# A change to a kernel

A Trainium2 kernel in Tile for eight cores. Each change is traced through the code before it is run; then its result is given, and at the end why.

## The inputs

From the reference program:

~~~python
kernel_name = 'mk_conv_seq_d1_conv_nhwc256_r4_6969c6'
~~~

The reference program's inputs, by name, type and shape, before any split over the cores:

~~~text
x: bfloat16 [16, 56, 56, 64]
L0_conv_mask_h: bfloat16 [8, 56, 56]
L0_conv_mask_w: bfloat16 [8, 56, 56]
L0_conv_pos_w: bfloat16 [3, 3, 1, 64]
L0_conv_pos_b: bfloat16 [64]
L0_conv_ln1_g: bfloat16 [64]
L0_conv_ln1_b: bfloat16 [64]
L0_conv_q_w: bfloat16 [64, 64]
L0_conv_q_b: bfloat16 [64]
L0_conv_k_w: bfloat16 [64, 64]
L0_conv_k_b: bfloat16 [64]
L0_conv_v_w: bfloat16 [64, 64]
L0_conv_v_b: bfloat16 [64]
L0_conv_lepe_w: bfloat16 [5, 5, 1, 64]
L0_conv_lepe_b: bfloat16 [64]
L0_conv_out_w: bfloat16 [64, 64]
L0_conv_out_b: bfloat16 [64]
L0_conv_ln2_g: bfloat16 [64]
L0_conv_ln2_b: bfloat16 [64]
L0_conv_fc1_w: bfloat16 [64, 256]
L0_conv_fc1_b: bfloat16 [256]
L0_conv_fc2_w: bfloat16 [256, 64]
L0_conv_fc2_b: bfloat16 [64]
~~~

## The kernel

This version passes the check below. Lines that stand in the diff are not repeated here, as marked.

~~~python
from concourse import mybir, bass
from concourse.libnrt import PhysicalAddress, get_dma_mask_from_physical, logical_to_physical_core_id
from concourse.kernels.custom_comms.operand import DstId, remote_transfer
AF = mybir.ActivationFunctionType
ALU = mybir.AluOpType
AX = mybir.AxisListType
BF = mybir.dt.bfloat16
F32 = mybir.dt.float32
H = 56
NH = 8
CH = 8
NCH = 7
TOK = CH * H
EPS = 1e-6
SCALE = 8 ** -0.5
LN_SHIFT = 10.0
RANKS = 8
def to_rank0(node_id_4, logical):
    phys = lambda lg: logical_to_physical_core_id(lg, node_id_4, trn_type="TRN2")
    me = logical % RANKS
    dst = phys(logical - me)
    masks = [get_dma_mask_from_physical(phys(logical - me + r), dst) for r in range(RANKS)]
    return me, dst, masks[me], sum(bin(m).count("1") for m in masks)
def input_shard_spec():
    return {"x": (("core_a", "core_b", "hbm"), None, None, None)}
def kernel(tc, ins, outs):
    nc = tc.nc
    g = lambda n: ins["L0_conv_" + n][tuple(slice(None) for _ in ins["L0_conv_" + n].shape)]
    out = outs[0]
    mm = nc.tensor.matmul
    V = nc.vector
    S = nc.scalar
    P_ = nc.gpsimd
    E_ = mybir.EngineType
    with (
        tc.sbuf_pool(name="cst", bufs=1) as cst,
        tc.sbuf_pool(name="big", bufs=1) as big,
# ... lines 38 to 44 stand in the diff
        xt = big.tile([112, 56, 64], BF, name="xt")
        xsrc = ins["x"][:, :, :, :].rearrange("b h w c -> (b h) w c")
        nc.sync.dma_start(out=xt[:, 0:28, :], in_=xsrc[:, 0:28, :])
        nc.sync.dma_start(out=xt[:, 28:56, :], in_=xsrc[:, 28:56, :])
        vrow = {}
        def ld(tile_, base, names, eng):
            r = 0
            for n in names:
                src = g(n)
                if n in ("pos_w", "lepe_w"):
                    src, cnt = src.rearrange("a b o c -> (a b o) c"), (9 if n == "pos_w" else 25)
                elif n == "fc1_b":
                    src, cnt = src.rearrange("(m f) -> m f", m=4), 4
                else:
                    src, cnt = src[None, :], 1
                eng.dma_start(out=tile_[r:r + cnt, 0, :], in_=src)
                vrow[n] = base + r
# ... lines 62 to 78 stand in the diff
                         pattern=[[-1, 128]], channel_multiplier=1)
        V.memset(mq[32:64], 0.0)
# ... lines 81 to 92 stand in the diff
            hv = hm[32 * k:32 * k + 32, :]
            P_.affine_select(out=hv, in_=hv, compare_op=ALU.is_ge, fill=0.0, base=0,
                             pattern=[[-8, 4]], channel_multiplier=1)
            P_.affine_select(out=hv, in_=hv, compare_op=ALU.is_ge, fill=0.0, base=7,
                             pattern=[[8, 4]], channel_multiplier=-1)
        attcm = tc.sbuf_pool(name="att", bufs=1)
        att = attcm.__enter__()
        kt = att.tile([128, 64, 64], BF, name="kt")
        qe = att.tile([128, 4, 56, 56], BF, name="qe")
# ... lines 102 to 108 stand in the diff
        for t in vp:
            for sl in (t[:, 0:2, :], t[:, 58:60, :], t[:, 2:58, 0:1], t[:, 2:58, 29:30]):
                P_.memset(sl, 0.0)
        P_.memset(kt[:, 0:56, 56:64], 0.0)
        P_.memset(kt[:, 56:64, :], 0.0)
        P_.memset(eq[:, :, :, 56:64], 0.0)
        P_.memset(vs[0][:].rearrange("p a b -> p (a b)").bitcast(F32), 0.0)
        P_.memset(dwl[:].rearrange("p a b c d -> p (a b c d)").bitcast(F32), 0.0)
# ... lines 117 to 129 stand in the diff
            V.tensor_copy(tile_[:, 1, :], tile_[:, 0, :])
            pv = msp.tile([128, 48], F32, name="pv", tag="ms")
            mm(pv[:, 0:n], lhsT=tile_[:], rhs=ident[0:n, 0:n], start=True, stop=True)
            V.tensor_copy(vec[:, base:base + n], pv[:, 0:n])
            V.tensor_copy(vecb[:, base:base + n], pv[:, 0:n])
        for t in xp:
            for sl in (t[:, 0:1, :], t[:, 57:58, :], t[:, 1:57, 0:1], t[:, 1:57, 29:30]):
                V.memset(sl, 0.0)
        dwp = cst.tile([128, 2, 2, 3, 64], BF, name="dwp")
        V.memset(dwp[:].rearrange("p a b c d -> p (a b c d)").bitcast(F32), 0.0)
        avg = cst.tile([128, 128], BF, name="avg")
        V.memset(avg[:], 0.0)
        V.memset(avg[0:64, 0:64], 1.0 / 64)
        V.memset(avg[64:128, 64:128], 1.0 / 64)
        od = cst.tile([128, 2, 2, 2, 8], BF, name="od")
        V.memset(od[:], 0.0)
        for n2 in range(2):
            V.memset(od[0:64, n2, 0, n2, :], 1.0)
            V.memset(od[64:128, n2, 1, n2, :], 1.0)
        eps_t = cst.tile([128, 1], F32, name="eps_t")
        V.memset(eps_t[:], EPS)
        shift_t = cst.tile([128, 1], F32, name="shift_t")
# ... lines 152 to 162 stand in the diff
            V.tensor_copy(rid[64 * p:64 * p + 64, p, :], iid[64 * p:64 * p + 64, :])
        cen = cst.tile([128, 128], BF, name="cen")
        V.tensor_tensor(cen[:], ident[:], avg[:], ALU.subtract)
        id2 = cst.tile([64, 2, 64], BF, name="id2")
        V.tensor_copy(id2[:, 0, :], ident[0:64, 0:64])
        V.tensor_copy(id2[:, 1, :], ident[0:64, 0:64])
        identp = cst.tile([128, 4, 2, 16], BF, name="identp")
        V.tensor_copy(identp[:], ident[:].rearrange("p (i j r) -> p j i r", i=2, j=4))
        def diag(eng, dst, a, K, dx, base):
            hs = slice(64 * a, 64 * a + 64)
            src = vecb[hs, base:base + K * K].rearrange("p (y x) -> p y x", y=K)[:, :, dx:dx + 1]
            eng.tensor_tensor(dst, iid[hs].unsqueeze(1).to_broadcast([64, K, 64]),
                              src.to_broadcast([64, K, 64]), ALU.mult)
        warmup(14)
        vecprep(rows0, 10, 0)
        for p in range(2):
            for dx in range(3):
                wpos = p + dx - 1
                pair, a = wpos // 2, wpos % 2
# ... lines 182 to 198 stand in the diff
        fb = cst.tile([128, 8], F32, name="fb")
        def dense1():
            vecprep(rows1, 5, 10)
            pw = msp.tile([128, 192], F32, name="pw", tag="ms")
            mm(pw[:], lhsT=id2[:], rhs=w64[:], start=True, stop=True)
            V.tensor_copy(wraw[:, 0:3, :], pw[:].rearrange("p (a b) -> p a b", a=3))
            V.tensor_scalar(wgt[:, 0:3, :], wraw[:, 0:3, :], vc("ln1_g"), None, ALU.mult)
        def dense2():
            pwc = msp.tile([128, 3, 64], F32, name="pwc", tag="ms")
            mm(pwc[:], lhsT=cen[:], rhs=wgt[:, 0:3, :], start=True, stop=True)
            pb = msp.tile([128, 8], F32, name="pb", tag="ms")
            for i in range(2):
                hs = slice(64 * i, 64 * i + 64)
                for k in range(3):
                    mm(pb[hs, k:k + 1], lhsT=wraw[hs, k, :], rhs=vcb("ln1_b")[hs], start=True, stop=True)
            for i in range(2):
                hs = slice(64 * i, 64 * i + 64)
                V.tensor_copy(qbd[hs, hs], pwc[hs, 0, :])
                V.tensor_scalar(kbd[hs, hs], pwc[hs, 1, :], SCALE, None, ALU.mult)
            V.tensor_copy(vg[:], pwc[:, 2, :])
            V.tensor_tensor(fb[:, 0:3], pb[:, 0:3], vec[:, vrow["q_b"]:vrow["q_b"] + 3], ALU.add)
            V.tensor_scalar(fb[:, 1:2], fb[:, 1:2], SCALE, None, ALU.mult)
        mmax = cst.tile([128, 8], F32, name="mmax")
        msub = cst.tile([128, 8, 56], F32, name="msub")
        et = [cst.tile([128, 8, 56], BF, name=f"et{ax}") for ax in range(2)]
        def mask1():
            V.tensor_reduce(mmax[:], mq[:], axis=AX.X, op=ALU.max)
            V.tensor_tensor(msub[:], mq[:], mmax[:].unsqueeze(2).to_broadcast([128, 8, 56]), ALU.subtract)
            S.activation(eq[:, :, 0, 0:56], msub[:], AF.Exp)
            V.tensor_copy(eq[:, :, 1, 0:56], eq[:, :, 0, 0:56])
        def mask2(ax):
            pe_ = msp.tile([128, 8, 56], F32, name="pe", tag="ms")
            hs = slice(64 * ax, 64 * ax + 56)
# ... lines 232 to 243 stand in the diff
                    pair, a = wpos // 2, wpos % 2
                    diag(P_, dwl[64 * a:64 * a + 64, p, pair + 1], a, 5, dx, vrow["lepe_w"])
        def late1():
            pw = ptp.tile([128, 320], F32, name="pw", tag="pt")
            mm(pw[:], lhsT=id2[:], rhs=w64l[:], start=True, stop=True)
            V.tensor_copy(wraw[:, 3:8, :], pw[:].rearrange("p (a b) -> p a b", a=5))
            V.tensor_scalar(wgt[:, 3:7, :], wraw[:, 4:8, :], vc("ln2_g"), None, ALU.mult)
# ... lines 251 to 267 stand in the diff
            mm(po[:, 0:1], lhsT=obd[:], rhs=kvb[:], start=True, stop=True)
# ... lines 269 to 278 stand in the diff
        xh2 = big.tile([128, 56, 56], BF, name="xh2")
        st = {}
        def stats_c(src, key):
            pc = msp.tile([128, TOK], F32, name="pc", tag="ms")
            mm(pc[:], lhsT=cen[:], rhs=src, start=True, stop=True)
            sq = wk.tile([128, TOK], BF, name="sq", bufs=3)
            S.activation(sq[:], pc[:], AF.Square)
            st["sq", key] = sq
        def stats_v(key):
            pvv = msp.tile([128, TOK], F32, name="pvv", tag="ms")
            mm(pvv[:], lhsT=avg[:], rhs=st["sq", key][:], start=True, stop=True)
            lv = wk.tile([128, TOK], F32, name="lv")
            S.activation(lv[:], pvv[:], AF.Ln, bias=eps_t[:])
            rs = wk.tile([128, TOK], BF, name="rs", bufs=3)
            S.activation(rs[:], lv[:], AF.Exp, scale=-0.5)
            st["rs", key] = rs
        x1f = lambda c: x1[:, CH * c:CH * c + CH, :].rearrange("p h w -> p (h w)")
        def a_conv(c, p):
            r0 = CH * c
            if p == 0:
                st["px", c] = msp.tile([128, 2, CH, 28], F32, name="px", tag="ms")
            px = st["px", c]
            mats = []
            for s in range(2):
                pair = s - 1 if p == 0 else s
                for dy in range(3):
                    mats.append((dwp[:, p, s, dy, :], dy, pair))
            mats.append((rid[:, p, :], 1, 0))
            for k, (wt, dy, pair) in enumerate(mats):
                for i in range(2):
                    mm(px[64 * i:64 * i + 64, p], lhsT=wt,
                       rhs=xp[i][:, r0 + dy:r0 + dy + CH, 1 + pair:29 + pair],
                       start=(k == 0), stop=(k == len(mats) - 1))
        def a_x1(c):
            x1v = x1[:, CH * c:CH * c + CH, :].rearrange("p h (w a) -> p a h w", a=2)
            V.tensor_scalar(x1v, st["px", c][:], vc("pos_b"), None, ALU.add)
        def a_norm(c):
            xh = wk.tile([128, CH, 56], BF, name="xh")
            V.tensor_tensor(xh[:].rearrange("p h w -> p (h w)"), x1f(c), st["rs", c][:], ALU.mult)
            st["xh", c] = xh
# ... lines 319 to 332 stand in the diff
        def a_v(c):
            r0 = CH * c
            xh = st["xh", c]
            pv_ = msp.tile([128, CH, 64], F32, name="pv_", tag="ms")
            for rr in range(CH):
# ... lines 338 to 351 stand in the diff
                hs = slice(64 * i, 64 * i + 56)
                for n2 in range(2):
                    o_ = vst[hs, :, 128 * n2:128 * n2 + 128].rearrange("p r (j y) -> p r j y", j=4)
# ... lines 355 to 361 stand in the diff
                for hf in range(2):
                    for im in range(2):
                        ps_ = slice(64 * im + 32 * hf, 64 * im + 32 * hf + 32)
                        if ax == 0:
                            lhsT, rhs = kt[ps_, r, :], qe[ps_, :, r, :]
                        else:
                            lhsT, rhs = kt[ps_, :, r], qe[ps_, :, :, r]
                        mm(lg[64 * im:64 * im + 64, hf, 224 * rr:224 * rr + 224], lhsT=lhsT, rhs=rhs,
# ... lines 370 to 391 stand in the diff
            S.activation(ls[:], nd[:, 1], AF.Ln, scale=float(2.718281828459045 ** -LN_SHIFT))
            rr_ = wk.tile([128, 4, 56], F32, name="rr")
# ... lines 394 to 412 stand in the diff
                            yield "step"
        filler = lepe_steps()
        def fill(n):
            for _ in range(n):
                if next(filler, "gap") == "gap":
                    return
        identv = ident[:].rearrange("p (j i r) -> p i j r", j=4, i=2)
        def h_v(c):
            pt = ptp.tile([128, CH, 64], F32, name="pt", tag="pt")
# ... lines 422 to 430 stand in the diff
        def t1a(c):
            w0 = CH * c
            pp_ = msp.tile([128, CH, 56], F32, name="pp_", tag="ms")
            mm(pp_[:], lhsT=operm[:], rhs=ot[:, w0:w0 + CH, :], start=True, stop=False)
            mm(pp_[:], lhsT=obd[:], rhs=lep[:, w0:w0 + CH, :], start=False, stop=True)
# ... lines 436 to 448 stand in the diff
                a_norm(c0)
            if ok(c2):
                a_conv(c2, 0)
            if ok(c0):
                a_qk(c0)
            if ok(c1):
                stats_v(c1)
            if ok(c2):
                a_conv(c2, 1)
            if ok(c0):
                a_qe(c0, (0, 1))
            if ok(c2):
                a_x1(c2)
# ... lines 462 to 529 stand in the diff
                t1d(t - 3)
            if 0 <= t - 1 < NCH:
                stats_c(x2f(t - 1), ("t", t - 1))
# ... lines 533 to 614 stand in the diff
~~~

## The check

Each version is built for the chip and then run in the instruction-level simulator with its race detector on. The run must end, and the outputs must be finite and agree with the reference within bounds. A version can fail by a data race, a semaphore race, a deadlock, NaN or inf, wrong values, a read of memory that it has not written, or a refusal by the build. The simulator fills memory that was never written with NaN and refuses most reads of bytes that still belong to an earlier tile. Tile gives a tile its slot at its first write; tiles of one tag take their slots in the order in which the code first writes them, while other ready work may be reordered; a deadlock over slots is found when the kernel is built.

## Change 1, to the kernel above

~~~diff
--- before.py
+++ after.py
@@ -38,7 +38,9 @@
         tc.sbuf_pool(name="wk", bufs=2) as wk,
         tc.sbuf_pool(name="pp", bufs=4) as ppool,
     ):
-        apcm = tc.psum_pool(name="ap", bufs=8)
+        lgcm = tc.psum_pool(name="lg", bufs=2)
+        lgp = lgcm.__enter__()
+        apcm = tc.psum_pool(name="ap", bufs=4)
         msp = apcm.__enter__()
         mansched = tc.manual_schedule(engines={E_.PE, E_.Activation, E_.DVE})
         mansched.__enter__()
@@ -62,17 +64,14 @@
                 r += cnt
         rows0 = cst.tile([10, 2, 64], BF, name="rows0")
         rows1 = cst.tile([5, 2, 64], BF, name="rows1")
-        rows2 = cst.tile([33, 2, 64], BF, name="rows2")
+        rows2 = cst.tile([34, 2, 64], BF, name="rows2")
         w64 = cst.tile([64, 3, 64], BF, name="w64")
         w64l = cst.tile([64, 5, 64], BF, name="w64l")
         mq = cst.tile([128, 8, 56], BF, name="mq")
-        w2s = cst.tile([128, 4, 64], BF, name="w2s")
-        f2row = cst.tile([1, 64], BF, name="f2row")
+        w2s = cst.tile([128, 2, 64], BF, name="w2s")
         ld(rows0, 0, ["pos_w", "pos_b"], S)
         ld(rows1, 10, ["ln1_g", "ln1_b", "q_b", "k_b", "v_b"], S)
         S.preload_act_table_set("natural_log_exp_and_others")
-        for i, n in enumerate(["q_w", "k_w", "v_w"]):
-            nc.sync.dma_start(out=w64[:, i, :], in_=g(n)[:, :])
         ident = cst.tile([128, 128], BF, name="ident")
         V.memset(ident[:], 1.0)
         P_.affine_select(out=ident[:], in_=ident[:], compare_op=ALU.is_equal, fill=0.0, base=0,
@@ -81,12 +80,12 @@
         V.memset(mq[96:128], 0.0)
         nc.sync.dma_start(out=mq[0:56], in_=g("mask_w").rearrange("n q k -> q n k"))
         nc.sync.dma_start(out=mq[64:120], in_=g("mask_h").rearrange("n q k -> q n k"))
-        ld(rows2, 15, ["lepe_w", "lepe_b", "out_b", "ln2_g", "ln2_b", "fc1_b"], nc.sync)
+        for i, n in enumerate(["q_w", "k_w", "v_w"]):
+            nc.sync.dma_start(out=w64[:, i, :], in_=g(n)[:, :])
+        ld(rows2, 15, ["lepe_w", "lepe_b", "out_b", "ln2_g", "ln2_b", "fc1_b", "fc2_b"], nc.sync)
         nc.sync.dma_start(out=w64l[:, 0, :], in_=g("out_w")[:, :])
         nc.sync.dma_start(out=w64l[:, 1:5, :], in_=g("fc1_w").rearrange("c (m f) -> c m f", m=4))
-        for i in range(2):
-            nc.sync.dma_start(out=w2s[64 * i:64 * i + 64], in_=g("fc2_w").rearrange("(m f) c -> f m c", m=4))
-        nc.sync.dma_start(out=f2row[:], in_=g("fc2_b")[None, :])
+        nc.sync.dma_start(out=w2s[:], in_=g("fc2_w").rearrange("(m f) c -> f m c", m=2))
         hm = cst.tile([128, 4], F32, name="hm")
         P_.memset(hm[:], 1.0)
         for k in range(4):
@@ -102,7 +101,7 @@
         eq = cst.tile([128, 8, 2, 64], BF, name="eq")
         dwl = cst.tile([128, 2, 3, 5, 64], BF, name="dwl")
         obd = cst.tile([128, 128], BF, name="obd")
-        f1bd = cst.tile([128, 4, 128], BF, name="f1bd")
+        f1 = cst.tile([128, 2, 128], BF, name="f1")
         xp = [big.tile([128, 58, 30], BF, name=f"xp{i}") for i in range(2)]
         vp = [big.tile([128, 60, 30], BF, name=f"vp{i}") for i in range(2)]
         vs = [att.tile([128, CH, 272], BF, name=f"vs{i}") for i in range(NCH)]
@@ -117,13 +116,12 @@
         for t in vs[1:]:
             P_.memset(t[:].rearrange("p a b -> p (a b)").bitcast(F32), 0.0)
         P_.memset(obd[:], 0.0)
-        P_.memset(f1bd[:], 0.0)
         warm = msp.tile([128, 4, 128], F32, name="warm", tag="ms")
         def warmup(n):
             for k in range(n):
                 mm(warm[:, k % 4], lhsT=ident[:], rhs=ident[:], start=True, stop=True)
-        vec = cst.tile([128, 48], F32, name="vec")
-        vecb = cst.tile([128, 48], BF, name="vecb")
+        vec = cst.tile([128, 49], F32, name="vec")
+        vecb = cst.tile([128, 49], BF, name="vecb")
         vc = lambda n, k=0: vec[:, vrow[n] + k:vrow[n] + k + 1]
         vcb = lambda n, k=0: vecb[:, vrow[n] + k:vrow[n] + k + 1]
         def vecprep(tile_, n, base):
@@ -152,11 +150,9 @@
         V.memset(shift_t[:], -LN_SHIFT)
         qbd = cst.tile([128, 128], BF, name="qbd")
         kbd = cst.tile([128, 128], BF, name="kbd")
-        ones1 = cst.tile([1, 128], BF, name="ones1")
         rid = cst.tile([128, 2, 64], BF, name="rid")
         for t in (qbd, kbd, rid):
             V.memset(t[:], 0.0)
-        V.memset(ones1[:], 1.0)
         iid = cst.tile([128, 64], BF, name="iid")
         V.tensor_tensor(iid[:], ident[:, 0:64], ident[:, 64:128], ALU.add)
         for p in range(2):
@@ -182,17 +178,6 @@
                 s = pair + 1 if p == 0 else pair
                 diag(V, dwp[64 * a:64 * a + 64, p, s], a, 3, dx, vrow["pos_w"])
         warmup(16)
-        for q in range(7):
-            ps = msp.tile([128, 4, 2, 56], F32, name="ms", tag="ms")
-            for k in range(4):
-                w2 = 4 * q + k
-                mm(ps[:, k], lhsT=xt[:, 2 * w2:2 * w2 + 2, :], rhs=ident[0:112, 0:112], start=True, stop=True)
-            for i in range(2):
-                o_ = xp[i][:, 1:57, 1 + 4 * q:5 + 4 * q].rearrange("p h w -> p w h")
-                if i == 0:
-                    V.tensor_copy(o_, ps[:, :, i, :])
-                else:
-                    S.copy(o_, ps[:, :, i, :])
         wraw = cst.tile([128, 8, 64], BF, name="wraw")
         wgt = cst.tile([128, 7, 64], BF, name="wgt")
         vg = cst.tile([128, 64], BF, name="vg")
@@ -232,12 +217,27 @@
             for n in range(8):
                 mm(pe_[:, n], lhsT=eq[hs, n], rhs=ident[hs, hs], start=True, stop=True)
             V.tensor_copy(et[ax][:], pe_[:])
+        mask1()
+        for q in range(7):
+            ps = msp.tile([128, 4, 2, 56], F32, name="ms", tag="ms")
+            for k in range(4):
+                w2 = 4 * q + k
+                mm(ps[:, k], lhsT=xt[:, 2 * w2:2 * w2 + 2, :], rhs=ident[0:112, 0:112], start=True, stop=True)
+            for i in range(2):
+                o_ = xp[i][:, 1:57, 1 + 4 * q:5 + 4 * q].rearrange("p h w -> p w h")
+                if i == 0 and q < 4:
+                    V.tensor_copy(o_, ps[:, :, i, :])
+                else:
+                    S.copy(o_, ps[:, :, i, :])
+            if q == 3:
+                dense1()
+            if q == 6:
+                dense2()
         kvb = cst.tile([128, 1], BF, name="kvb")
         ob = cst.tile([128, 1], F32, name="ob")
         operm = cst.tile([128, 128], BF, name="operm")
-        f2b = cst.tile([128, 64], F32, name="f2b")
         def late0():
-            vecprep(rows2, 33, 15)
+            vecprep(rows2, 34, 15)
             for p in range(2):
                 for dx in range(5):
                     wpos = p + dx - 2
@@ -251,17 +251,19 @@
         def late2():
             pwc = ptp.tile([128, 4, 64], F32, name="pwc", tag="pt")
             mm(pwc[:], lhsT=cen[:], rhs=wgt[:, 3:7, :], start=True, stop=True)
+            V.tensor_copy(f1[:].rearrange("p m f -> p (m f)"), pwc[:].rearrange("p a b -> p (a b)"))
             for i in range(2):
                 hs = slice(64 * i, 64 * i + 64)
                 V.tensor_copy(obd[hs, hs], wraw[hs, 3, :])
-                V.tensor_copy(f1bd[hs, :, hs], pwc[hs])
         def late3():
-            pb = ptp.tile([128, 8], F32, name="pb", tag="pt")
-            for i in range(2):
-                hs = slice(64 * i, 64 * i + 64)
-                for k in range(4):
-                    mm(pb[hs, k:1 + k], lhsT=wraw[hs, 4 + k, :], rhs=vcb("ln2_b")[hs], start=True, stop=True)
-            V.tensor_tensor(fb[:, 3:7], pb[:, 0:4], vec[:, vrow["fc1_b"]:vrow["fc1_b"] + 4], ALU.add)
+            pb = ptp.tile([128, 2], F32, name="pb", tag="pt")
+            for m in range(2):
+                mm(pb[:, m:m + 1], lhsT=wraw[0:64, 4 + 2 * m:6 + 2 * m, :].rearrange("p a b -> p (a b)"),
+                   rhs=vcb("ln2_b")[0:64], start=True, stop=True)
+            r = vrow["fc1_b"]
+            for h in range(2):
+                hs = slice(64 * h, 64 * h + 64)
+                V.tensor_tensor(fb[hs, 3:5], pb[hs, :], vec[hs, r + h:r + h + 3:2], ALU.add)
             V.tensor_copy(kvb[:], fb[:, 2:3])
         def late4():
             po = ptp.tile([128, 132], F32, name="po", tag="pt")
@@ -269,10 +271,6 @@
             mm(po[:, 4:132], lhsT=identp[:], rhs=obd[:], start=True, stop=True)
             V.tensor_tensor(ob[:], po[:, 0:1], vc("out_b"), ALU.add)
             V.tensor_copy(operm[:], po[:, 4:132])
-        def late5():
-            pf = ptp.tile([128, 64], F32, name="pf", tag="pt")
-            mm(pf[:], lhsT=ones1[:], rhs=f2row[:], start=True, stop=True)
-            V.tensor_copy(f2b[:], pf[:])
         x1 = big.tile([128, 56, 56], BF, name="x1")
         vw = big.tile([128, 56, 56], BF, name="vw")
         x2 = big.tile([128, 56, 56], BF, name="x2")
@@ -319,14 +317,14 @@
         def a_qk(c):
             r0 = CH * c
             xhf = st["xh", c][:].rearrange("p h w -> p (h w)")
-            pq = msp.tile([128, TOK], F32, name="pq", tag="ms")
-            mm(pq[:], lhsT=qbd[:], rhs=xhf, start=True, stop=True)
+            lg = lgp.tile([128, 2, 512], F32, name="lg")
+            pq, pk = lg[:, 0, 0:TOK], lg[:, 1, 0:TOK]
+            mm(pq, lhsT=qbd[:], rhs=xhf, start=True, stop=True)
             qb_ = wk.tile([128, CH, 56], BF, name="qb")
-            V.tensor_scalar(qb_[:].rearrange("p h w -> p (h w)"), pq[:], fb[:, 0:1], None, ALU.add)
+            V.tensor_scalar(qb_[:].rearrange("p h w -> p (h w)"), pq, fb[:, 0:1], None, ALU.add)
             st["qb", c] = qb_
-            pk = msp.tile([128, CH, 56], F32, name="pk", tag="ms")
-            mm(pk[:], lhsT=kbd[:], rhs=xhf, start=True, stop=True)
-            S.activation(kt[:, r0:r0 + CH, 0:56], pk[:], AF.Identity, bias=fb[:, 1:2])
+            mm(pk, lhsT=kbd[:], rhs=xhf, start=True, stop=True)
+            V.tensor_scalar(kt[:, r0:r0 + CH, 0:56], pk.rearrange("p (h w) -> p h w", h=CH), fb[:, 1:2], None, ALU.add)
         def a_qe(c, ns):
             for n in ns:
                 V.tensor_scalar(qe[:, n, CH * c:CH * c + CH, :], st["qb", c][:], hm[:, n:n + 1], None, ALU.mult)
@@ -338,14 +336,14 @@
                 for i in range(2):
                     hs = slice(64 * i, 64 * i + 64)
                     mm(pv_[64 * i:64 * i + 56, rr], lhsT=xh[hs, rr, :], rhs=vg[hs, :], start=True, stop=True)
-            pvps = []
+            pvp = msp.tile([128, 2, CH, 28], F32, name="pvp", tag="ms")
             for i in range(2):
                 hs = slice(64 * i, 64 * i + 64)
-                pvp = msp.tile([128, CH, 28], F32, name="pvp", tag="ms")
                 for a in range(2):
-                    mm(pvp[64 * a:64 * a + 64], lhsT=vg[hs, :],
+                    mm(pvp[64 * a:64 * a + 64, i], lhsT=vg[hs, :],
                        rhs=xh[hs].rearrange("p h (w a) -> p a h w", a=2)[:, a], start=True, stop=True)
-                S.activation(vp[i][:, 2 + r0:2 + r0 + CH, 1:29], pvp[:], AF.Identity, bias=fb[:, 2:3])
+            for i in range(2):
+                S.activation(vp[i][:, 2 + r0:2 + r0 + CH, 1:29], pvp[:, i], AF.Identity, bias=fb[:, 2:3])
             vevac(vs[c], pv_, S.copy)
         def vevac(vst, pv_, copy):
             for i in range(2):
@@ -355,7 +353,7 @@
                     o_ = o_[:, :, :, 16 * i + 8 * n2:16 * i + 8 * n2 + 8]
                     i_ = pv_[hs].rearrange("p r (j a d) -> p r j a d", j=4, a=2)[:, :, :, n2]
                     copy(o_, i_)
-        def logits(ax, r0):
+        def logits(ax, r0, p2, pr):
             lg = lgp.tile([128, 2, 512], F32, name="lg")
             for rr in range(2):
                 r = r0 + rr
@@ -370,22 +368,20 @@
                            start=True, stop=True)
             p1 = ppool.tile([128, 2, 448], BF, name="p1", bufs=2)
             S.activation(p1[:], lg[:, :, 0:448], AF.Exp)
-            p2 = ppool.tile([128, 2, 2, 224], BF, name="p2", bufs=6)
             e = et[ax][:].rearrange("p (a n) q -> p a (n q)", a=2).unsqueeze(2).to_broadcast([128, 2, 2, 224])
-            V.tensor_tensor(p2[:], p1[:].rearrange("p a (r x) -> p a r x", r=2), e, ALU.mult)
-            return p2
-        def av(p2, vst, row, nd, pr):
-            for rr in range(2):
+            V.tensor_tensor(p2[:, :, 2 * pr:2 * pr + 2, :], p1[:].rearrange("p a (r x) -> p a r x", r=2), e, ALU.mult)
+        def av(p2, vst, row, nd):
+            for rr in range(4):
                 for n2 in range(2):
                     for j in range(4):
                         x0 = 56 * (2 * (j % 2) + n2)
-                        mm(nd[32 * j:32 * j + 32, 0, 2 * pr + rr, :],
+                        mm(nd[32 * j:32 * j + 32, 0, rr, :],
                            lhsT=vst[:, row + rr, 128 * n2 + 32 * j:128 * n2 + 32 * j + 32],
                            rhs=p2[:, j // 2, rr, x0:x0 + 56], start=(n2 == 0), stop=(n2 == 1))
             for n2 in range(2):
                 for j in range(4):
                     x0 = 56 * (2 * (j % 2) + n2)
-                    mm(nd[32 * j:32 * j + 32, 1, 2 * pr:2 * pr + 2, :], lhsT=od[:, n2],
+                    mm(nd[32 * j:32 * j + 32, 1, :, :], lhsT=od[:, n2],
                        rhs=p2[:, j // 2, :, x0:x0 + 56], start=(n2 == 0), stop=(n2 == 1))
         def normalize(nd, dst):
             ls = wk.tile([128, 4, 56], F32, name="ls")
@@ -394,19 +390,19 @@
             S.activation(rr_[:], ls[:], AF.Exp, scale=-1.0, bias=shift_t[:])
             V.tensor_tensor(dst, nd[:, 0], rr_[:], ALU.mult)
         def lepe_steps():
-            for c in range(NCH):
-                pl = plp.tile([128, 2, 56, 4], F32, name="pl")
+            for c in range(4):
                 for p in range(2):
+                    pl = plp.tile([128, 56, 7], F32, name="pl")
                     for k in range(15):
                         s, dy = divmod(k, 5)
                         for i in range(2):
                             for b in range(2):
-                                mm(pl[64 * i + 32 * b:64 * i + 32 * b + 32, p],
+                                mm(pl[64 * i + 32 * b:64 * i + 32 * b + 32],
                                    lhsT=dwl[:, p, s, dy, 32 * b:32 * b + 32],
-                                   rhs=vp[i][:, dy:dy + 56, s + 4 * c:s + 4 * c + 4],
+                                   rhs=vp[i][:, dy:dy + 56, s + 7 * c:s + 7 * c + 7],
                                    start=(k == 0), stop=(k == 14))
-                        if p == 1 and k == 14:
-                            V.tensor_scalar(lep[:, CH * c:CH * c + CH, :].rearrange("p (w a) h -> p a h w", a=2),
+                        if k == 14:
+                            V.tensor_scalar(lep[:, 14 * c + p:14 * c + 14:2, :].rearrange("p w h -> p h w"),
                                             pl[:], vc("lepe_b"), None, ALU.add)
                             yield "gap"
                         else:
@@ -422,9 +418,7 @@
             for k in range(CH):
                 w = CH * c + k
                 for i in range(2):
-                    for b, n in ((0, 32), (1, 24)):
-                        o0 = 64 * i + 32 * b
-                        mm(pt[o0:o0 + n, k], lhsT=vw[:, w, 32 * b:32 * b + n], rhs=identv[:, i], start=True, stop=True)
+                    mm(pt[64 * i:64 * i + 56, k], lhsT=vw[:, w, :], rhs=identv[:, i], start=True, stop=True)
             vevac(vs[c], pt, V.tensor_copy)
         ot = big.tile([128, 56, 56], BF, name="ot")
         x2f = lambda c: x2[:, CH * c:CH * c + CH, :].rearrange("p w h -> p (w h)")
@@ -436,13 +430,11 @@
             V.scalar_tensor_tensor(x2[:, w0:w0 + CH, :], pp_[:], ob[:, 0:1],
                                    x1[:, :, w0:w0 + CH].rearrange("p h w -> p w h"), ALU.add, ALU.add)
         def t1d(c):
-            V.tensor_tensor(xh2[:, CH * c:CH * c + CH, :].rearrange("p w h -> p (w h)"), x2f(c), st["rs", "t", c][:], ALU.mult)
+            V.tensor_tensor(xh2[:, CH * c:CH * c + CH, :].rearrange("p w h -> p (w h)"), x2f(c), st["rs", ("t", c)][:], ALU.mult)
         lep = big.tile([128, 56, 56], BF, name="lep")
         for t in range(NCH + 2):
             c2, c1, c0 = t, t - 1, t - 2
             ok = lambda c: 0 <= c < NCH
-            if t == 1:
-                dense2()
             if ok(c1):
                 stats_c(x1f(c1), c1)
             if ok(c0):
@@ -462,68 +454,52 @@
             if ok(c0):
                 a_v(c0)
                 a_qe(c0, (2, 3))
-            if t == 0:
-                dense1()
-            if t == 1:
-                mask1()
             if t in (2, 3):
                 mask2(t - 2)
             if t == 4:
                 late0()
         apcm.__exit__(None, None, None)
-        lgcm = tc.psum_pool(name="lg", bufs=2, reuse_waits="tile")
-        lgp = lgcm.__enter__()
         ndcm = tc.psum_pool(name="nd", bufs=2, reuse_waits="tile")
         ndp = ndcm.__enter__()
         plcm = tc.psum_pool(name="pl", bufs=1, reuse_waits="tile")
         plp = plcm.__enter__()
         ptcm = tc.psum_pool(name="pt", bufs=1, reuse_waits="tile")
         ptp = ptcm.__enter__()
-        late = [late1, late2, late3, late4, late5]
-        NP = 4 * NCH
-        p2s, nds = {}, {}
-        def do_av(n):
-            ax, m = divmod(n, NP)
-            c, pr = divmod(m, 4)
-            if pr % 2 == 0:
-                nds[n] = ndp.tile([128, 2, 4, 56], F32, name="nd")
-            nd = nds[n - pr % 2]
-            av(p2s.pop(n), vs[c], 2 * pr, nd, pr % 2)
-            if pr % 2 == 1:
-                if ax == 0:
-                    h0 = CH * c + 4 * (pr // 2)
-                    dst = vw[:, :, h0:h0 + 4].rearrange("p w h -> p h w")
-                else:
-                    if pr == 1:
-                        st["ot", c] = ot[:, CH * c:CH * c + CH, :]
-                    dst = st["ot", c][:, 4 * (pr // 2):4 * (pr // 2) + 4, :]
-                normalize(nd, dst)
-        def stats_v_t(c):
-            st["sq", "t", c] = st["sq", ("t", c)]
-            stats_v(("t", c))
-            st["rs", "t", c] = st["rs", ("t", c)]
-        done = 0
-        for n in range(2 * NP + 12):
-            if n < 2 * NP:
-                ax, m = divmod(n, NP)
-                p2s[n] = logits(ax, CH * (m // 4) + 2 * (m % 4))
-            lag = 2 if done < NP else 4
-            if done < 2 * NP and done + lag <= n:
-                if done == NP:
+        lates = [late1, late2, late3, late4]
+        NG = 2 * NCH
+        p2s = {}
+        def do_av(g):
+            ax, m = divmod(g, NG)
+            c, half = divmod(m, 2)
+            nd = ndp.tile([128, 2, 4, 56], F32, name="nd")
+            av(p2s.pop(g), vs[c], 4 * half, nd)
+            x0 = CH * c + 4 * half
+            normalize(nd, vw[:, :, x0:x0 + 4].rearrange("p w h -> p h w") if ax == 0 else ot[:, x0:x0 + 4, :])
+        for n in range(4 * NG + 5):
+            g, pr = divmod(n, 2)
+            if g < 2 * NG:
+                ax, m = divmod(g, NG)
+                if pr == 0:
+                    p2s[g] = ppool.tile([128, 2, 4, 224], BF, name="p2", bufs=4)
+                logits(ax, 4 * m + 2 * pr, p2s[g], pr)
+            if pr == 1:
+                if 1 <= g <= NG:
+                    do_av(g - 1)
+                if NG <= g - 2 < 2 * NG:
+                    do_av(g - 2)
+                if g == NG + 1:
                     h_v(0)
-                do_av(done)
-                if done >= NP and done % 4 == 1 and (done - NP) // 4 + 1 < NCH:
-                    h_v((done - NP) // 4 + 1)
-                done += 1
-            if n >= 2 and n % 2 == 0 and late:
-                late.pop(0)()
-            fill(4)
+            else:
+                if g % 2 == 1 and NG + 3 <= g < 2 * NG + 1:
+                    h_v((g - NG - 1) // 2)
+                if n >= 2 and lates:
+                    lates.pop(0)()
+                fill(5 if g < NG else 4)
         fill(1000)
         ptcm.__exit__(None, None, None)
         plcm.__exit__(None, None, None)
         ndcm.__exit__(None, None, None)
-        lgcm.__exit__(None, None, None)
-        t1cm = tc.psum_pool(name="t1", bufs=8, reuse_waits="tile")
+        t1cm = tc.psum_pool(name="t1", bufs=4, reuse_waits="tile")
         msp = t1cm.__enter__()
         for t in range(NCH + 3):
             if 0 <= t - 3 < NCH:
@@ -533,82 +509,67 @@
             if t < NCH:
                 t1a(t)
             if 0 <= t - 2 < NCH:
-                stats_v_t(t - 2)
+                stats_v(("t", t - 2))
         t1cm.__exit__(None, None, None)
-        lgcm = tc.psum_pool(name="lg2", bufs=2, reuse_waits="tile")
-        lgp = lgcm.__enter__()
-        ndcm = tc.psum_pool(name="nd2", bufs=3, reuse_waits="tile")
-        ndp = ndcm.__enter__()
+        prcm = tc.psum_pool(name="pr", bufs=2, reuse_waits="tile")
+        prp = prcm.__enter__()
         mansched.__exit__(None, None, None)
         attcm.__exit__(None, None, None)
         latecm = tc.sbuf_pool(name="late", bufs=1, reuse_waits="tile")
         late = latecm.__enter__()
-        res = late.tile([128, 56, 64], BF, name="res")
-        GW = 2 * TOK + 16
-        gls = []
-        for i in range(2):
-            t = late.tile([128, 4, GW], BF, name=f"gl{i}")
-            V.memset(t[:, :, 2 * TOK:], 0.0)
-            gls.append(t)
-        ev = [late.tile([128, RANKS, 64 * CH * len(u)], BF, name=f"ev{i}") for i, u in enumerate(((0, 1), (2, 3), (4, 5), (6,)))]
-        outv = out[:, :, :, :].rearrange("(r b) h w c -> b h r (w c)", b=2)
-        units = [(0, 1), (2, 3), (4, 5), (6,)]
-        def fc1(u, m):
-            gl = gls[u % 2]
-            lg = lgp.tile([128, 2, 512], F32, name="lg")
-            k = len(units[u])
-            for i, c in enumerate(units[u]):
-                mm(lg[:, i, 0:TOK].rearrange("p (w h) -> p w h", w=CH), lhsT=f1bd[:, m, :],
-                   rhs=xh2[:, CH * c:CH * c + CH, :], start=True, stop=True)
-            S.activation(gl[:, m, 0:k * TOK].rearrange("p (a x) -> p a x", a=k), lg[:, 0:k, 0:TOK], AF.Gelu,
-                         bias=fb[:, 3 + m:4 + m])
-        def fc2(u, q):
-            gl = gls[u % 2]
-            i, hf = divmod(q, 2)
-            if i >= len(units[u]):
-                return
-            c = units[u][i]
-            w0 = CH * c
-            if hf == 0:
-                st["pr", c] = ndp.tile([128, CH, 64], F32, name="nd")
-            pr = st["pr", c]
-            for k in range(4 * hf, 4 * hf + 4):
-                for m in range(5):
-                    for im in range(2):
-                        hs = slice(64 * im, 64 * im + 64)
-                        if m < 4:
-                            o0 = i * TOK + k * 56
-                            mm(pr[64 * im:64 * im + 64, k], lhsT=gl[hs, m, o0:o0 + 64], rhs=w2s[hs, m, :],
-                               start=(m == 0), stop=False)
-                        else:
-                            mm(pr[64 * im:64 * im + 56, k], lhsT=x2[hs, w0 + k, :], rhs=ident[hs, hs],
-                               start=False, stop=True)
-            if hf == 1:
-                V.tensor_tensor(res[:, w0:w0 + CH, :], pr[:], f2b[:].unsqueeze(1).to_broadcast([128, CH, 64]), ALU.add)
-        def send(cc, u):
-            n = 64 * CH * len(units[u])
-            x0 = 64 * CH * units[u][0]
-            src = res[:].rearrange("p w c -> p (w c)")[:, x0:x0 + n]
+        res = [late.tile([112, 2, 4, 64], BF, name=f"res{c}") for c in range(NCH)]
+        ev = [late.tile([112, RANKS, 512], BF, name=f"ev{c}") for c in range(NCH)]
+        outv = out[:, :, :, :].rearrange("b h w c -> h b (w c)")
+        def fc1(c):
+            gl = late.tile([128, 2, 2, TOK], BF, name="gl", bufs=2)
+            st["gl", c] = gl
+            for m in range(2):
+                lg = lgp.tile([128, 2, 512], F32, name="lg")
+                for i in range(2):
+                    hs = slice(64 * i, 64 * i + 64)
+                    mm(lg[:, i, 0:TOK], lhsT=f1[hs, m, :], rhs=xh2[hs, CH * c:CH * c + CH, :], start=True, stop=True)
+                S.activation(gl[:, m], lg[:, :, 0:TOK], AF.Gelu, bias=fb[:, 3 + m:4 + m])
+        def fc2(c):
+            gl = st["gl", c]
+            pr = prp.tile([128, CH, 56], F32, name="pr")
+            for m in range(2):
+                for i in range(2):
+                    mm(pr[64 * i:64 * i + 64], lhsT=w2s[:, m, :], rhs=gl[:, m, i, :], start=(m == 0), stop=(m == 1))
+            rc = late.tile([128, 4, 2, 56], BF, name="rc", bufs=2)
+            V.scalar_tensor_tensor(rc[:].rearrange("p k a h -> p a k h"), pr[:].rearrange("p (a k) h -> p a k h", a=2),
+                                   vc("fc2_b"), x2[:, CH * c:CH * c + CH, :].rearrange("p (a k) h -> p a k h", a=2),
+                                   ALU.add, ALU.add)
+            st["rc", c] = rc
+        def fin(c):
+            rc = st["rc", c]
+            pT = prp.tile([128, 4, 128], F32, name="pT")
+            for k in range(4):
+                mm(pT[0:112, k], lhsT=rc[:, k].rearrange("p a h -> p (a h)"), rhs=ident[:], start=True, stop=True)
+            V.tensor_copy(res[c][:].rearrange("p b k c -> p k b c"), pT[0:112].rearrange("p k (b c) -> p k b c", b=2))
+        def send(cc, c):
             for arm in tc.SwitchCoreId([E_.Pool, E_.SP], n=256):
                 me, dst, mask, total = to_rank0(arm.node_id_4 & 1, arm.logical % 128)
                 pa = PhysicalAddress.from_phys(dst)
                 cc.remote_dma_fused([remote_transfer(
                     dst_ids=[DstId(rid=arm.pa.rid, pnc=pa.pnc)], dma_engine_mask=mask,
-                    remote_sem=cc.sems[u].sem, src=src, dst=ev[u][:, me, :])])
+                    remote_sem=cc.sems[c].sem, src=res[c][:].rearrange("p b k c -> p (b k c)"), dst=ev[c][:, me, :])])
                 if me == 0:
-                    cc.wait_inc(cc.sems[u], total, acquire=[ev[u][:]])
-                    for i in range(2):
-                        nc.sync.dma_start(out=outv[i, :, :, x0:x0 + n], in_=ev[u][64 * i:64 * i + 56])
-        with tc.collective(replica_groups=[list(range(RANKS))], shared_outs=[t[:] for t in ev], sems=len(units)) as cc:
-            for u in range(len(units) + 1):
+                    cc.wait_inc(cc.sems[c], total, acquire=[ev[c][:]])
+                    for a in range(2):
+                        x0 = 64 * (CH * c + 4 * a)
+                        nc.sync.dma_start(out=outv[:, :, x0:x0 + 256],
+                                          in_=ev[c][56 * a:56 * a + 56].rearrange("p r (b x) -> p (r b) x", b=2))
+        with tc.collective(replica_groups=[list(range(RANKS))], shared_outs=[t[:] for t in ev], sems=NCH) as cc:
+            for c in range(NCH + 2):
                 with tc.manual_schedule(engines={E_.PE, E_.Activation, E_.DVE}):
-                    for m in range(4):
-                        if u < len(units):
-                            fc1(u, m)
-                        if u > 0:
-                            fc2(u - 1, m)
-                if u > 0:
-                    send(cc, u - 1)
+                    if c < NCH:
+                        fc1(c)
+                    if 0 <= c - 2:
+                        fin(c - 2)
+                    if 0 <= c - 1 < NCH:
+                        fc2(c - 1)
+                if c >= 2:
+                    send(cc, c - 2)
         latecm.__exit__(None, None, None)
-        ndcm.__exit__(None, None, None)
+        prcm.__exit__(None, None, None)
         lgcm.__exit__(None, None, None)
~~~

### Trace

**Step 1. Hunks in order.**
- PSUM: pool `lg` (2 bufs) now opens first; `ap` drops from 8 to 4 bufs.
- `rows2` grows to 34 rows and takes `fc2_b`; `w2s` is [128,2,64]; `f2row`, `ones1`, `f2b` and `late5` go; the q/k/v weight DMAs move later.
- `f1bd` becomes `f1` [128,2,128]; `vec` and `vecb` have 49 columns.
- The transpose loop moves below `mask1()` and now calls `dense1` and `dense2`.
- `late2` and `late3` are rebuilt for two hidden halves.
- `a_qk` uses one `lg` tile; `a_v` puts both `i` into one `pvp` tile.
- `logits`, `av` and `do_av` work on groups of four rows; lepe works on 7-column stripes; `h_v` loses its 32/24 split.
- Tail: per-chunk `fc1`, `fc2`, `fin`, `send`, with 7 semaphores, pool `pr` and a `t1` of 4 bufs.

**Step 2. PSUM space.** `lg` is 2×512×4 = 4096 B, two banks, so two bufs take 4. `ap` has 4 one-bank slots, total 8. Later nd 2 + pl 1 + pt 1 = 4, total 8. Then t1 4; then `pr` (8×56×4 = 1792 B, one bank) and `pT` (2048 B), two each, 4. Every phase fits in exactly 8 banks.

**Step 3. Can four `ms` slots deadlock under manual order?** `warm` is tile 0, `pv` tile 1, ps0 2, ps1 3; ps2 needs `warm`, whose last use `warmup(16)` is earlier on the PE. A middle trip writes pc, px, pvv, pv_, pvp. `pvp` can take the slot of `pc`, read by Square earlier in the trip; the next `pc` can take that of `pvv` or of `px`, read before by Ln and by `a_x1`. No tile waits on a reader placed after its own write. Closed.

**Step 4. Moved calls.** `mask1()` reads `mq` (DMA issued above) and writes `eq` and `msub`, declared above it. `dense1` at q=3 uses `wraw`, `wgt`, `w64`; `dense2` at q=6 uses `cen`, `qbd`, `kbd`, `fb`, all created before. Rows count 25+1+1+1+1+4+1 = 34, and 15+34 = 49 columns. Closed.

**Step 5. `a_qk`.** `pq` and `pk` lie in separate banks of one tile, both from full-row matmuls, both read by the vector engine. `kt[:, r0:r0+CH, 0:56]` gets [128,8,56] from the rearranged `pk`. Sound.

**Step 6. `a_v`: do the two `i` matmuls share a bank from different row tiles?** The lines are `pvp = msp.tile([128, 2, CH, 28], F32, ...)` and `mm(pvp[64 * a:64 * a + 64, i], lhsT=vg[hs, :], rhs=xh[hs]...)`. The tile is 2×8×28×4 = 1792 B, hence one bank.
- i=0: rows 0–63, outputs at partitions 0–63 (a=0) and 64–127 (a=1), bytes 0–895.
- i=1: rows 64–127, outputs at the same partitions, bytes 896–1791.

So (i=0,a=0) and (i=1,a=0) come from different row tiles and write the same bank and quadrants, with 224 columns each. The Trainium skill's PSUM page states that different row tiles may not access the same bank at once, that software must order them, and that the collision is an error at four or more columns per matmul. Its TensorE page says matmuls in distinct row groups run concurrently, starting about 4 ns apart. Between the two stands only (i=0,a=1), another column tile, which can overlap as well. Both are PE instructions, so queue order is all there is; Tile adds no wait between TensorE writes of different row tiles. Disjoint bytes do not help, since a bank is one RAM. The removed code made a `pvp` per `i`, so each row tile had its own bank. This one stays open as a fault.

**Step 7. Other half-row matmuls.** `pv_` writes `64 * i` partitions from rows `64 * i`: different quadrants. `logits` puts `hf` in separate banks of `lg`. `fc1` writes `lg[:, i, 0:TOK]`, one bank per `i`. `late3` uses rows 0:64 alone. `dense2`'s `pb` pairs rows with their own quadrants. Only `pvp` breaks the pattern.

**Step 8. Attention groups.** NG = 14 and n runs 0..60. `do_av(0..13)` falls at g = 1..14, `do_av(14..27)` at g = 16..29. Live p2 at g=16: groups 14, 15, 16, within 4 bufs. `h_v(0)` runs at g=15, after `do_av(13)`; `h_v(1)` at g=17 for group 16 at g=18; `h_v(6)` at g=27 for group 26 at g=28. In `av`, each accumulation pair finishes n2=0 and 1 for a column set before the next set in that quadrant starts. Closed.

**Step 9. Does lepe finish, given `fill` returns at a gap?** There are 8 groups of 15 steps. Fourteen calls of 5 give four groups and 10 steps; two calls of 4 end the fifth; the other 15 calls finish three groups in 12. All are done before `fill(1000)`. Last stripe: s + 7c + 7 = 2+21+7 = 30, in range; `lep` slice 42+p:56:2 has 7 entries.

**Step 10. MLP and output indices.** `f1` column 64h+f of half m is hidden block 2m+h; `vec[hs, r + h:r + h + 3:2]` picks r+h and r+h+2, which agrees, as does `w2s` with `m=2`. `rc` is (k,a,h); `fin` puts (a,h) on 112 partitions, and `send` reads `56 * a` with `x0 = 64 * (CH * c + 4 * a)`. Keys `("t", c)` agree in `stats_c`, `stats_v`, `t1d`. `gl` and `rc` need two live copies and have two bufs. Sends 0..6 use sems 0..6.

**Step 11. Weighing.** Indices, slots and semaphores hold as far as printed. The one fault standing is `pvp`: two row tiles writing one bank and quadrant with no ordering, reached first at t=2 in `a_v(0)`. The likely report is a PSUM bank conflict. Doubt remains over whether the two matmuls are caught as overlapping, with one matmul between them. The forecast is B.

Verdict before the run: it fails with a data race (chance of passing: 33 in 100).

### Result

The version was refused by the build.

~~~text
AssertionError: scalar_tensor_tensor: out lowers to [[448, 128], [56, 2], [112, 4], [1, 56]], which has 3 free dimensions of more than one element; the compiler back end takes at most two besides the partition dimension (contiguous dimensions merge: slice or rearrange the operand so that they do, or issue one scalar_tensor_tensor per outer index) (the compiler back end: "ScalarTensorTensor instruction requires 2D or 3D inputs")
~~~

## Trying a fix

The message is about the `out` operand of a `scalar_tensor_tensor`. In `fc2`, `rc` is [128, 4, 2, 56], so a partition row has 4*2*56 = 448 elements. The view `"p k a h -> p a k h"` gives `a` step 56 and count 2, `k` step 112 and count 4, `h` step 1 and count 56. These are exactly the printed pairs. `a` and `k` cannot merge, because four steps of 112 are not 56, and `k` and `h` cannot either, so three free dimensions remain where two are allowed. The added `fc2` line set this off. The repair has to keep the (k, a, h) layout that `fin` reads, so the instruction is issued once per `a`. The other printed `scalar_tensor_tensor`, into `x2`, has only two free dimensions.

~~~diff
--- before.py
+++ after.py
@@ -537,7 +537,8 @@
                     mm(pr[64 * i:64 * i + 64], lhsT=w2s[:, m, :], rhs=gl[:, m, i, :], start=(m == 0), stop=(m == 1))
             rc = late.tile([128, 4, 2, 56], BF, name="rc", bufs=2)
-            V.scalar_tensor_tensor(rc[:].rearrange("p k a h -> p a k h"), pr[:].rearrange("p (a k) h -> p a k h", a=2),
-                                   vc("fc2_b"), x2[:, CH * c:CH * c + CH, :].rearrange("p (a k) h -> p a k h", a=2),
-                                   ALU.add, ALU.add)
+            for a in range(2):
+                x0 = CH * c + 4 * a
+                V.scalar_tensor_tensor(rc[:, :, a, :], pr[:, 4 * a:4 * a + 4, :], vc("fc2_b"),
+                                       x2[:, x0:x0 + 4, :], ALU.add, ALU.add)
             st["rc", c] = rc
         def fin(c):
~~~

Each output is now step 112 count 4 and step 1 count 56, two free dimensions; both inputs are contiguous runs of 224. The two writes cover `rc` once, with the same values, and add no tile or bank. Semaphores remain Tile's work. What may surface is a fault that the refusal hid, above all the two row tiles in `pvp` of step 6, which this patch leaves alone. That doubt keeps the odds moderate. Chance of passing: 72 in 100.

The patched version failed with a data race.

~~~text
concourse.bass_interp.WorkerRaceCondition: Worker process crashed during simulation: 1 (exit code 1), 2 (exit code 1), 3 (exit code 1), 4 (exit code 1), 5 (exit code 1), 6 (exit code 1), 7 (exit code 1), 8 (exit code 1)
Worker 1 raised bass_rust.PsumBankConflict: PSUM bank conflict (core 0): PE WRITE(pvp_519) and the earlier PE WRITE(pvp_519) both use PSUM bank 4, partitions 0-31, and nothing orders them: the earlier instruction is PE instruction #350 and engine PE is only synchronized with PE instructions through #284. PSUM collision: two Tensor Engine matmuls from different row tiles (stationary operands at SBUF partitions 0 and 64, tiling mode 64x64) write the same PSUM bank quadrant (partitions 0-63 and 0-63) without ordering. The PE array runs different row tiles of one tiling mode concurrently; on trn2  [cut]
[cut]
~~~

### A second try, on top of the first

The first fault is gone: the build passed, and the race that it hid now shows. It is the `pvp` fault of step 6 of the trace. The message's stationary operands at SBUF partitions 0 and 64 are `vg[hs, :]` for `i` = 0 and 1. The colliding partitions 0-63 are the output of `a` = 0, and bank 4 is the one bank that the 1792-byte tile fills. The end of the message is cut. The slip came with the single `pvp` for both `i`. Each row tile needs a bank of its own, so `pvp` is created inside the loop over `i` again, with its activation; one larger tile would double every `ms` slot. The other printed half-row matmuls keep their row tiles in separate banks or separate quadrants, as step 7 finds.

~~~diff
--- before.py
+++ after.py
@@ -337,12 +337,11 @@
                     hs = slice(64 * i, 64 * i + 64)
                     mm(pv_[64 * i:64 * i + 56, rr], lhsT=xh[hs, rr, :], rhs=vg[hs, :], start=True, stop=True)
-            pvp = msp.tile([128, 2, CH, 28], F32, name="pvp", tag="ms")
             for i in range(2):
                 hs = slice(64 * i, 64 * i + 64)
+                pvp = msp.tile([128, CH, 28], F32, name="pvp", tag="ms")
                 for a in range(2):
-                    mm(pvp[64 * a:64 * a + 64, i], lhsT=vg[hs, :],
+                    mm(pvp[64 * a:64 * a + 64], lhsT=vg[hs, :],
                        rhs=xh[hs].rearrange("p h (w a) -> p a h w", a=2)[:, a], start=True, stop=True)
-            for i in range(2):
-                S.activation(vp[i][:, 2 + r0:2 + r0 + CH, 1:29], pvp[:, i], AF.Identity, bias=fb[:, 2:3])
+                S.activation(vp[i][:, 2 + r0:2 + r0 + CH, 1:29], pvp[:], AF.Identity, bias=fb[:, 2:3])
             vevac(vs[c], pv_, S.copy)
         def vevac(vst, pv_, copy):
~~~

Two live `pvp` tiles occupy two banks, so the row tiles no longer meet. A middle trip now writes six `ms` tiles over four slots: each can take the slot of a tile whose last reader stands earlier in the code. The space stays at eight banks. Later phases and the sends had not necessarily been reached, so a further hidden fault remains possible. Chance of passing: 84 in 100.

The patched version passed the check.

The runs confirm both faults and both cures for the check; the patched version was not run on a chip. The price is a sixth `ms` tile in a middle trip, where the shared `pvp` made five, and a second vector instruction in each `fc2`. Laying `rc` out as (a, k, h) would also bring the output within two free dimensions, but `fin` would then not find (a, h) as one run for its `lhsT`; that version was not built or run. "the 1792-byte tile fills" is false: a bank has 2048 bytes. "Each row tile needs a bank of its own" is too wide: in `pv_` separate quadrants suffice.

## Why change 1 failed

The rule for the refusal comes from the build's message: a `scalar_tensor_tensor` takes at most two free dimensions that do not merge. Before the change `fc2` had no such instruction: a `tensor_tensor` added the bias into `res`, and the residual came through a matmul against `ident`.

The second rule is in the Trainium skill's PSUM page: matmuls from different row tiles of one tiling mode may not write one bank and quadrant at once, and software has to order them. Tile gives two TensorE instructions queue order alone, which does not do that. One `pvp` tile for each `i` protected these lines before the change.

On a chip. The build refuses this version, so no program exists and nothing reaches a chip.

The trace in hindsight. The indices in step 10 hold, but the step missed the fault. It read `rc` only for its order, "`rc` is (k,a,h)", and followed the indices into `fin` and `send`, without writing out the output operand of the vector instruction as step and count pairs. It is also false where it says that `rc` needs two live copies: each trip calls `fin(c - 2)` before `fc2(c - 1)`, so one `rc` is read before the next is written. Only `gl` needs two, and the second `rc` buffer does no harm.

Step 6 found the second fault, and the run of the first try bears it out: once the build passed, the detector reported the two row tiles in `pvp`. That also settles the doubt in step 11 whether the pair is caught with one matmul between them. Step 7 holds as well: the patched version passed with the other half-row matmuls as they were.

Step 11 is false where it calls `pvp` the one fault standing: the operand in `fc2` was another, and it came first. The verdict was right that the version fails and wrong about how, since the build refused it before any race could be looked for.

To carry over. When a change adds a `scalar_tensor_tensor` with rearranged or sliced operands, write each operand as step and count pairs, merge what is contiguous, and count the free dimensions left: the build's message allows at most two. A refusal by the build hides what the detector would say, so a race found in the trace stays open until a version that builds has run.
